# A change to a kernel

A Trainium2 kernel in raw Bass. Each change is traced through the code before it is run; then its result is given, and at the end why.

## The inputs

From the reference program:

~~~python
kernel_name = 'mk_seq_preln_d1_jaxref_r4_938cf9'
~~~

The reference program's inputs, by name, type and shape:

~~~text
L0_attn_hidden_states: float32 [8, 512, 512]
L0_attn_wq_a: float32 [384, 512]
L0_attn_q_norm_w: float32 [384]
L0_attn_wq_b: float32 [3072, 384]
L0_attn_wkv_a: float32 [192, 512]
L0_attn_kv_norm_w: float32 [128]
L0_attn_wkv_b: float32 [4096, 128]
L0_attn_wo: float32 [512, 2048]
L0_ffn_gate_w: float32 [512, 1536]
L0_ffn_up_w: float32 [512, 1536]
L0_ffn_down_w: float32 [1536, 512]
L0_ffn_gate_scale: float32 [1536]
L0_ffn_up_scale: float32 [1536]
L0_ffn_down_scale: float32 [512]
~~~

## The kernel

This version passes the check below. Parts that the changes do not touch are left out, as marked.

~~~python
from contextlib import ExitStack
import concourse.bass as bass
import numpy as np
from concourse import mybir
F32 = mybir.dt.float32
F16 = mybir.dt.float16
F8 = mybir.dt.float8e4
I32 = mybir.dt.int32
U16 = mybir.dt.uint16
ALU = mybir.AluOpType
ACT = mybir.ActivationFunctionType
AX_X = mybir.AxisListType.X
P = 128
B, S, H = 8, 512, 512
NH = 16
QL, KL = 384, 128
DN, DR, DV = 128, 64, 128
DQK = DN + DR
FF = 1536
NT = S // P
# ... lines 21 to 23 left out
HR = DR // 2
EPS_LN = 1e-5
EPS_RMS = 1e-6
XS = 2.0**6
WS = 2.0**8
QS = 2.0**6
# ... lines 30 to 32 left out
CS = 2.0**-7
# ... lines 34 to 37 left out
PROJ = 1.0 / (XS * WS)
# ... lines 39 to 44 left out
def chunk_of(i):
    return i - 1 if 1 <= i <= NC_HEADS else None
# ... lines 47 to 53 left out
N_CT = NH + 1
B_PLAIN = 2
N_DUO = NH // 2 - 1
# ... lines 57 to 65 left out
N_ROT = 2 * NT
# ... lines 67 to 72 left out
def build(nc, x, w_a, w_pe, w_nope, w_k, w_v, w_o, norm_cols, kv_norm_row, w_ffn,
          gate_scale, up_scale, down_scale, ident_d, cos_d, sin_d, out):
    ctx = ExitStack()
    with ctx:
        def sb(name, shape, dt):
            return ctx.enter_context(nc.sbuf_tensor(name, shape, dt))
        def sem(name):
            return ctx.enter_context(nc.semaphore(name))
# ... lines 81 to 93 left out
        bn = sb("bn", [P, NT, 6], F32)
        mv = sb("mv", [P, NT, 2], F32)
# ... lines 96 to 98 left out
        rs_t = sb("rs_t", [P, 8], F32)
# ... lines 100 to 139 left out
        CT = carve(o_misc + 4608, F16, 2, S)
# ... lines 141 to 144 left out
        KN, KPE = KRAW[:, :, 0:KL], KRAW[:, :, KL:KL + DR]
# ... lines 146 to 157 left out
        QPE = carve(o_qpe, F16, NH, NT, 2 * DR)
# ... lines 159 to 176 left out
        STG = carve(o_xt, F16, 2, NT, H)
        STG_FIRST = WFF[:, 3 * NK * FF - 2 * NT * H:].rearrange("p (a t h) -> p a t h", a=2, t=NT)
# ... lines 179 to 208 left out
        bank = [ctx.enter_context(nc.psum_tensor(f"bank{i}", [P, 512], F32)) for i in range(4, 8)]
        SC = ctx.enter_context(nc.psum_tensor("scores", [P, 4, 512], F32))
        BQ, BC, BO, BT = bank
# ... lines 212 to 214 left out
        VBANK_END = ((BQ[:, :], BC[:, :]), (SC[:, 0], SC[:, 1]))
        RBANK = (BO[:, :], BT[:, :])
        SETUP_KBANK = (BQ, BT, BC, BO)
        KBANK = (SC[:, 0], SC[:, 1], SC[:, 3], BO)
        QBANK = (BQ, BQ, SC[:, 2], BT)
        VBANK_LAST = (BQ, BC)
        VBANK_LATE = (BQ, SC[:, 2])
        DBANK = (BO, BT, BC)
        def order_of_duo(b, j):
            return b * (NH * NT) + 8 * j + (NT if j == N_DUO - 1 else 0)
        def order_of_head(b, h):
# ... lines 226 to 231 stand in the diff
        def by_act(b, i, t):
# ... lines 233 to 238 stand in the diff
            "ld_id", "ld_const", "ld_ncol", "ld_a", "ld_pe", "ld_k", "ld_v", "ld_x", "ld_res", "ld_dsc",
            "stored", "turn", "c_cols", "k_scaled", "ab_psum", "vo_psum", "w_hi", "w_lo", "ab_cp", "ab_hi", "ab_lo",
# ... lines 241 to 244 left out
            "qpp", "rot4", "rot", "qpeh", "qpel",
            "lat", "qap", "qah", "qal", "mxr", "shift",
            "sp", "ex", "ph", "pl", "den", "rden", "ctp", "cth", "ctl", "outp", "outr",
# ... lines 248 to 257 left out
        class Chain:
            def __init__(self, eng, name, base):
                self.eng, self.sem, self.base, self.n = eng, s[name], base, 0
            def add(self, ins):
                self.n += 1
                ins.then_inc(self.sem, 1)
            def wait(self):
                self.eng.wait_ge(self.sem, self.base + self.n)
# ... lines 266 to 289 left out
        def rot_first(first):
            return N_ROT_SETUP if first else N_ROT_FFN
# ... lines 292 to 313 left out
        def _(sp):
# ... lines 315 to 334 left out
            def rope_rows(i, par):
                if isinstance(i, int):
                    src = QPE[:, i].rearrange("p t d -> p (t d)")
                else:
                    src = QPE.rearrange("p h t d -> p (h t d)")[:, bass.ds(i * (NT * 2 * DR), NT * 2 * DR)]
                sp.sem_inc(s["turn"])
                sp.dma_start_transpose(Q1[:, par, :].rearrange("p (t q) -> p t q", t=NT), src).then_inc(q1_t[par], 16)
            def prob_rows_hi(g, par, half):
                two = slice(2 * half, 2 * half + 2)
                sp.wait_ge(s["ph"], NT * g + 2 * half + 2)
                sp.sem_inc(s["turn"])
                sp.dma_start_transpose(PT[:, par, 0, two].rearrange("p t k q -> p (t k) q"),
                                       PH[:, par, two, :].rearrange("p t k -> p (t k)")).then_inc(p_t[par][half], 16)
            def prob_rows_lo(g, par, half):
                two = slice(2 * half, 2 * half + 2)
                sp.wait_ge(s["pl"], 2 * g + half + 1)
                sp.sem_inc(s["turn"])
                sp.dma_start_transpose(PT[:, par, 1, two].rearrange("p t k q -> p (t k) q"),
                                       PL[:, par, two, :].rearrange("p t k -> p (t k)")).then_inc(p_t[par][half], 16)
            def head(i, base, par, ahead=True, first=False):
                g = base + i
                if ahead:
                    sp.wait_ge(s["sp"], NT * g + NT)
                    rope_rows(i + 2, par)
# ... lines 359 to 366 stand in the diff
                    sp.wait_ge(s["sp"], NT * (b * NH + i) + NT)
                    rope_rows(i + 2, i % 2)
                if i == 1:
                    sp.wait_ge(s["rot"], (b + 1) * 2 * N_ROT)
                    sp.sem_inc(s["turn"])
# ... lines 372 to 377 stand in the diff
                        late_blocks(b, N_DUO - 1)
                    prob_rows_lo(b * NH + i, i % 2, half)
# ... lines 380 to 383 left out
            def next_input(b):
                sp.wait_ge(s["qkv"], (b + 1) * 2 * NT)
                if isinstance(b, int) and b == 0:
                    sp.wait_ge(s["qpel"], N_ROT)
# ... lines 388 to 392 left out
            def turn_input(b, p, stg):
                sp.wait_ge(s["xs"], (b + 1) * 2 * NT)
                for half in range(2):
                    two = slice(2 * half, 2 * half + 2)
                    sp.sem_inc(s["turn"])
                    sp.dma_start_transpose(XT1[:, p, two].rearrange("p t k q -> p (t k) q"),
                                           stg[:, p, two, :].rearrange("p t h -> p (t h)")).then_inc(s["xt1"], 16)
# ... lines 400 to 427 left out
            def sums_of_blocks(j):
                sp.wait_ge(s["t_lo"], j + 1)
                sp.dma_start(w_duo[j, :, :, W_T1:W_T1 + 4], WVO[:, 2 * j:2 * j + 2].rearrange(
                    "p h a (m n) -> p h (a m) n", m=2)).then_inc(s["t_out"], 16)
            def early_blocks(b, j):
# ... lines 433 to 435 left out
                else:
                    sp.wait_ge(s["outp"], order_of_duo(b, j - 1) + N_EARLY)
                sp.dma_start(WB[:, :, 0:N_EARLY], w_duo[j, :, :, 0:N_EARLY]).then_inc(s["w_early"], 16)
            def late_blocks(b, j):
                if j > 0:
                    sp.wait_ge(s["outp"], order_of_duo(b, j - 1) + 8)
                sp.dma_start(WB[:, :, N_EARLY:], w_duo[j, :, :, N_EARLY:]).then_inc(s["w_late"], 16)
            def batch(b, last, first=False, plain=False, ahead=True):
                base = b * NH
                stg = STG_FIRST if first else STG
                for i in range(NH):
                    if i == 6:
                        sp.wait_ge(s["qpel"], (b + 1) * N_ROT)
                    if i == 1 and plain:
                        sp.wait_ge(s["rot"], (b + 1) * 2 * N_ROT)
                    if plain:
                        head(i, base, i % 2, ahead=i < NH - 2, first=first)
                    else:
                        duo_head(b, i)
                    if not plain:
                        if i >= 4 and i % 2 == 0:
                            early_blocks(b, i // 2 - 1)
                        elif 5 <= i < NH - 1:
                            late_blocks(b, i // 2 - 1)
# ... lines 460 to 474 stand in the diff
                        weight_chunk(chunk_of(i) + 2)
                if plain and not first:
                    sums_of_blocks(N_DUO - 1)
                sp.wait_ge(s["ctp"], (b + 1) * N_CT)
# ... lines 479 to 535 left out
        def _(pe):
# ... lines 537 to 569 left out
            def latent(which, t, setup=False):
                xt = (lambda p, k: XT[:, p, k, tile(t)]) if setup else (lambda p, k: XT1[:, p, t, k, :])
                c0, c1 = (0, QL) if which == "q" else (QL, NA)
                dst = latent_banks(setup)[which][t][:, 0:c1 - c0]
                for k in range(NK):
                    m = mul3(pe, dst, lambda p: xt(p, k), lambda p: WA[:, p, k, c0:c1], k == 0, k == NK - 1)
                m.then_inc(s["qkv"], 1)
# ... lines 577 to 626 left out
            def rotated_ahead(a, n):
                if n == 0:
                    for half in range(2):
                        pe.wait_ge(qt_t[half], a * 32 + 32)
                elif n > 1:
                    pe.wait_ge(s["rot4"], a * N_ROT + n - 1)
                rotated(a, n, RBANK[n % 2])
# ... lines 634 to 682 left out
            def values_by_halves(b, par, dsts, ready=(), halves=range(2)):
                for half in halves:
# ... lines 685 to 687 left out
                    cols, two = slice(2 * half * P, 2 * half * P + 2 * P), slice(2 * half, 2 * half + 2)
# ... lines 689 to 749 left out
                    mul3(pe, (OBANK_END if b >= B_PLAIN and not final else OBANK)[t], lambda p: CT[:, p, tile(t)], w, True, True).then_inc(s["outp"], 1)
# ... lines 751 to 777 left out
            def duo_late(b, j, last=False):
# ... lines 779 to 782 left out
                for x, w, bk, start in (LATE[1:] + LATE[:1]) if last else LATE:
                    if last:
                        pe.wait_ge(s["outr"], base + (4 if x == X_S3 else 3))
                    if x == X_O2:
                        pe.wait_ge(s["cth"], b * N_CT + min(2 * j + 4, 2 * N_DUO))
                        pe.wait_ge(s["ctl"], b * N_CT + min(2 * j + 4, 2 * N_DUO))
                    duo_product(j, x, w, DBANK[bk], start).then_inc(s["outp"], 2 if x == X_S3 else 1)
            def duo_step(b, i):
# ... lines 791 to 799 left out
                    duo_early(b, (i - 4) // 2, (1,) if i == 4 else (1, 2, 3))
                elif i >= 5:
# ... lines 802 to 811 stand in the diff
                    pe.wait_ge(s["ab_lo"], (pair * 2 + par + 2) // 4 * NQ)
                if ahead:
                    absorb(pair * 2 + par + 2, b * NH + pair * 2 + par + 2)
                if not first:
                    project_out(b, *before(pair, par))
            def attention(b, last, first):
# ... lines 818 to 820 left out
                rotated_ahead(b, rot_first(first))
                if first:
                    pe.wait_ge(s["ab_cp"], N_AB - N_AB_FIRST)
                pe.wait_ge(s["kt_t"], b * 32 + 32)
                scores(b, 0, 0)
# ... lines 826 to 838 stand in the diff
                    for i in range(2, NH - 2):
                        head_step(b, i // 2, i % 2, weights=True)
                else:
                    with pe.Fori(1, NH // 2 - 1) as pair:
                        head_step(b, pair, 0)
                        head_step(b, pair, 1)
# ... lines 845 to 897 left out
            def ffn(b, last, first):
# ... lines 899 to 939 left out
                def downs_by_tile(order):
                    for c, t in order:
# ... lines 942 to 944 left out
                        for p in range(2):
                            m = pe.matmul(SC[:, t, :], lhsT=FU[:, c % 4, p, tile(t)], rhs=WD[:, c, :], start=False,
# ... lines 947 to 949 left out
                def keep_warm(n, dst):
                    for _ in range(n):
                        pe.matmul(dst, lhsT=WG[:, 0, 0, :], rhs=WD[:, 0, :], start=True, stop=True)
# ... lines 953 to 959 stand in the diff
                    first_gates(0, (1, 0))
                    keep_warm(6, SC[:, 0])
                    for t in range(2, NT):
                        x_transposes(u, t, XN2)
                    keep_warm(3, SC[:, 0])
                    first_gates(1, (0, 1))
                else:
                    for t in range(NT):
                        if t == 2:
                            pe.wait_ge(s["outr"], (b + 1) * (NH * NT))
                            latent("k", 3)
# ... lines 971 to 1008 left out
        def _(act):
            def absorbed_hi(m):
                act.wait_ge(s["ab_psum"], m + 1)
                _, _, src, dst, scale = ab_step(m)
                act.activation(dst(0), by_head(src), ACT.Copy, scale=scale).then_inc(s["w_hi"], 1)
            def absorbed_copy(m):
# ... lines 1015 to 1017 left out
                _, _, src, _, scale = ab_step(m)
# ... lines 1019 to 1022 left out
            def absorbed_both(m):
                act.wait_ge(s["ab_psum"], m + 1)
                _, _, src, dst, scale = ab_step(m)
                act.activation(dst(0), by_head(src), ACT.Copy, scale=scale).then_inc(s["ab_hi"], 1)
                absorbed_copy(m)
            def output_hi(h):
                act.wait_ge(s["vo_psum"], h + 1)
                src, dst, scale = vo_step(h)
# ... lines 1031 to 1047 left out
            def x_hi(u, tiles=range(NT)):
                for t in tiles:
                    act.wait_ge(s["xtp"], u * NT + t + 1)
                    act.activation(XT[:, 0, :, tile(t)], SC[:, t, :].rearrange("p (k n) -> p k n", k=NK), ACT.Copy,
                                   scale=XS).then_inc(s["xth"], 1)
            def latent(a, i, setup=False):
                which, t = latents_order(setup)[i]
                n, raw = (QL, QN[:, t, :]) if which == "q" else (KL, KRAW[:, t, :])
                src = latent_banks(setup)[which][t]
                act.wait_ge(s["qkv"], a * (2 * NT) + (i + 1))
                if not (setup and i == 0):
                    act.wait_ge(s["ssq"], a * (2 * NT) + i)
                col = 0 if which == "q" else 1
                act.activation(JUNK[:, 0:n], src[:, 0:n], ACT.Square, scale=float(PROJ / np.sqrt(n)),
                               accum_out=ss[:, t, col:col + 1]).then_inc(s["ssq"], 1)
                act.activation(raw, src[:, 0:QL if which == "q" else KL + DR], ACT.Copy).then_inc(s["lat"], 1)
# ... lines 1064 to 1127 left out
            def probs_divided(b, i):
# ... lines 1129 to 1137 left out
                for t in range(NT):
# ... lines 1139 to 1146 left out
                    else:
                        act.activation(PH[:, par, t, :], exps(i)[:, t, :], ACT.Copy,
                                       scale=rden_duo[:, par, t:t + 1]).then_inc(s["ph"], 1)
                        act.activation(exps(i)[:, t, :], exps(i)[:, t, :], ACT.Copy,
                                       scale=rden_duo[:, par, t:t + 1]).then_inc(s["nm"], 1)
                    if t == 0 and i >= 2:
                        context_hi(b, i - 2)
            def head_step(i, base, par, chunk=None, weights=False):
                g = base + i
                if weights:
                    output_hi(i)
                probs(g, par, False)
                if chunk is not None:
                    round_half(chunk)
                    round_rest(chunk)
                qa_hi(g + 2, par)
            def sum_hi(j):
                act.wait_ge(s["t_sum"], 10 * (j + 1))
                act.wait_ge(s["outp"], (NH + 2 * j + 2) * NT)
                act.wait_ge(s["t_plain"], 16 * 3 * (j + 1))
                act.activation(WVO[:, 2 * j].rearrange("p a n -> p (a n)"), T32.rearrange("p m n -> p (m n)"),
                               ACT.Copy).then_inc(s["t_hi"], 1)
            def context_hi(b, i):
                j = i // 2
                act.wait_ge(s["cth"], b * N_CT + i + 1)
                if i % 2 == 0:
                    act.wait_ge(s["outp"], b * (NH * NT) + max(0, 8 * j - 8))
                    act.activation(XP[j % 2][:, 0, X_E1], BC[:, 0:HB], ACT.Copy, scale=1.0 / NS).then_inc(s["x_hi"], 1)
                else:
# ... lines 1176 to 1181 stand in the diff
                    act.wait_ge(s["qpel"], (b + 1) * N_ROT)
                    act.wait_ge(s["pl"], 2 * (b * NH + STG_STEPS[0]))
                else:
                    act.wait_ge(s["xs"], b * 2 * NT + 2 * t)
                act.activation(STG[:, 0, t, :], XN[:, t, :], ACT.Copy).then_inc(s["xs"], 1)
            def attention(b, last, first, plain):
# ... lines 1188 to 1190 left out
                if not plain:
# ... lines 1192 to 1208 left out
                if not plain:
                    rot_hi(b, N_ROT_FFN)
                if first:
                    round_half(0)
                    round_rest(0)
                    for i in range(2, NH - 2):
                        head_step(i, base, i % 2, chunk=chunk_of(i), weights=True)
# ... lines 1216 to 1225 stand in the diff
                        qa_hi(base + i + 2, i % 2)
                        if i in STG_STEPS and not last:
                            next_rows_hi(b, STG_STEPS.index(i))
                for k in range(2):
# ... lines 1230 to 1232 left out
                    if plain:
                        probs(base + i, k, False)
                    else:
                        probs(base + i, k, False, halves_landed(b, i), (b, i - 2))
                    if first and k == 0:
# ... lines 1238 to 1243 stand in the diff
                    round_half(chunk_of(NH - 1))
                    round_rest(chunk_of(NH - 1))
# ... lines 1246 to 1254 stand in the diff
                x_hi(b + 1, (2, 3))
                latent(b + 1, 2 * NT - 1)
            def ffn(b, last, first):
                def tanh(c):
                    par = c % 2
                    act.wait_ge(s["gu"], 2 * (b * NF + c) + 1)
                    act.activation(TH[:, par, :], GBANK(c)[:, :], ACT.Tanh, scale=gsc[:, c:c + 1]).then_inc(s["th"], 1)
                def fused_hi(c):
# ... lines 1263 to 1265 left out
                    act.activation(FU[:, c % 4, 0, :], FT[:, c % 2, :], ACT.Copy).then_inc(s["fh"], 1)
# ... lines 1267 to 1272 left out
                for c in range(NF):
                    n = c - 1 - CHUNK_ROT
                    chunk = ffn_chunk(c) if first else None
# ... lines 1276 to 1300 left out
            def rope_weights_hi(j):
                act.activation(WPE[:, 0, j, :], g_pe[:, j, :], ACT.Copy,
                               scale=ncol[:, j:j + 1]).then_inc(s["w_hi"], 1)
# ... lines 1304 to 1326 left out
        def _(dve):
            def split_lo(dst, src, scale, hi):
                return dve.scalar_tensor_tensor(out=dst, in0=src, scalar=scale, in1=hi, op0=ALU.mult, op1=ALU.subtract)
# ... lines 1330 to 1400 left out
            def next_norm(b, part):
                done = (0, 2, 4, 9, 15)[part]
                ch = Chain(dve, "ln1_chain", b * LN1_N + done)
                if part < 2:
                    dve.wait_ge(s["ld_x"], b * 32 + 32)
                    for k in (2 * part, 2 * part + 1):
                        ch.add(dve.bn_stats(bn[:, k, :], XN[:, k, :]))
                    ch.wait()
                elif part == 2:
                    ch.add(dve.memset(rs_t[:, 0:NT], 0.0))
                    for k in range(NT):
                        ch.add(dve.bn_aggr(mv[:, k, :], bn[:, k, :]))
                    ch.wait()
                else:
                    rsqrt(ch, mv[:, :, 1], NT, EPS_LN, range(0, 6) if part == 3 else range(6, RSQRT_OPS), out=rs_x[:],
                          scale=XS)
                assert done + ch.n == (2, 4, 9, 15, LN1_N)[part]
            def next_rows(b, t):
                if t == 0:
                    dve.wait_ge(s["ln1_chain"], (b + 1) * LN1_N)
                dve.tensor_scalar(XN[:, t, :], XN[:, t, :], mv[:, t, 0:1], rs_x[:, t:t + 1], ALU.subtract,
                                  ALU.mult).then_inc(s["x32"], 1)
# ... lines 1423 to 1431 left out
            def setup_roots(col, first=0, end=RSQRT_OPS):
# ... lines 1433 to 1435 left out
                rsqrt(ch, ss[:, :, col], NT, EPS_RMS, range(first, end), at=col * NT, out=rs_s[:, :, col],
                      scale=QS * PROJ)
# ... lines 1438 to 1447 left out
            def rot_products(a, n, src):
                t = n % NT
                dve.wait_ge(s["qpp"], a * N_ROT + n + 1)
                if n >= 2:
                    dve.wait_ge(s["rot"], a * 2 * N_ROT + 2 * n - 2)
                pair = src.rearrange("p (h d two) -> p h d two", d=HR, two=2)
                for m, tab in enumerate((cosT, sinT)):
                    r = dve.tensor_tensor(
                        TRG[:, n % 2, m].rearrange("p (h d two) -> p h d two", d=HR, two=2), pair,
                        tab[:, t, :].unsqueeze(1).unsqueeze(3).broadcast_to((P, NH // 2, HR, 2)), ALU.mult)
                r.then_inc(s["rot4"], 1)
            def rot_lo(a, n):
# ... lines 1460 to 1462 left out
                hi, lo = (slice(DR * o, DR * o + DR) for o in (t % 2, 1 - t % 2))
# ... lines 1464 to 1467 left out
            def absorbed_lo(m):
                _, _, src, dst, scale = ab_step(m)
# ... lines 1470 to 1497 left out
            def qa_lo(g, par):
                dve.wait_ge(s["qah"], g + 1)
                split_lo(QA[:, par, 1, :], BQ[:, :], QDOWN, QA[:, par, 0, :]).then_inc(s["qal"], 1)
            def maxima(g):
                for t in range(NT):
                    dve.wait_ge(s["sp"], NT * g + t + 1)
                    dve.tensor_reduce(mx[:, t:t + 1], SC[:, t, :], AX_X, ALU.max).then_inc(s["mxr"], 1)
                    dve.wait_ge(s["mxr"], NT * g + t + 1)
                    dve.tensor_scalar(shift[:, t:t + 1], mx[:, t:t + 1], -EXP_SCALE, LN_BOOST, ALU.mult,
                                      ALU.add).then_inc(s["shift"], 1)
            def sums_of_head(g, par, to=rden):
                dve.wait_ge(s["ex"], NT * g + NT)
                dve.tensor_scalar(dsum[:], esum[:, par, :], KS * VS * CS, None, ALU.mult).then_inc(s["den"], 1)
                dve.wait_ge(s["den"], sums_done(g))
                dve.reciprocal(to[:], dsum[:]).then_inc(s["rden"], 1)
# ... lines 1513 to 1521 stand in the diff
                done = g * NT if g < B_PLAIN * NH else order_of_head(g // NH, g % NH)
                if t == 0:
                    dve.wait_ge(s["rden"], sums_done(g))
                    if g >= B_PLAIN * NH:
                        dve.wait_ge(s["outr"], done)
                dve.wait_ge(s["outp"], done + t + 1)
                dve.scalar_tensor_tensor(out=XR[:, t, :], in0=banks[t], scalar=by[:, t:t + 1],
                                         in1=XR[:, t, :], op0=ALU.mult, op1=ALU.add).then_inc(s["outr"], 1)
            def reciprocals(b, i, halves=range(2)):
                g, par = b * NH + i, i % 2
                for half in halves:
                    two = slice(2 * half, 2 * half + 2)
                    dve.wait_ge(s["ex"], NT * g + 2 * half + 2)
                    for t in (2 * half, 2 * half + 1):
                        dve.tensor_scalar(dsum_duo[:, par, t:t + 1], esum[:, par, t:t + 1], 1.0 / NS, None,
                                          ALU.mult).then_inc(s["dsn"], 1)
                    dve.wait_ge(s["dsn"], ((b - B_PLAIN) * (2 * N_DUO) + i) * 4 + 2 * half + 2)
                    dve.reciprocal(rden_duo[:, par, two], dsum_duo[:, par, two]).then_inc(s["rdn"], 1)
            def context_rows(b, i):
                n, j, par = b * N_CT + i, i // 2, i % 2
                dve.wait_ge(s["ctp"], n + 1)
# ... lines 1543 to 1574 left out
            def add_last(b, k, done):
                dve.wait_ge(s["outp"], order_of_duo(b, N_DUO - 1) + (10 if k in (4, 5) else k + 1))
# ... lines 1577 to 1581 left out
            def duo_step(b, i):
# ... lines 1583 to 1597 left out
                    context_lo(b, i - 2)
                if i >= 4 and i % 2 == 0:
# ... lines 1600 to 1611 stand in the diff
                    next_norm(b, part)
                context(n - 1, slice(0, S))
                if rot is not None:
                    rot_lo(b, rot)
                if i == 1:
                    dve.wait_ge(s["ld_res"], b * 16 + 16)
                for t in range(NT):
                    add_out(g - 1, t)
                if ahead:
                    qa_lo(g + 2, par)
                if part in (2, 3):
                    next_norm(b, part + 1)
                if chunk is not None:
                    clip_chunk(chunk)
                    join_chunk(chunk)
            def attention(b, last, first):
                base = b * NH
                n0 = rot_first(first)
                rot_products(b, n0, RBANK[n0 % 2])
                maxima(base)
                if first:
                    rot_lo(0, NT)
                if b >= B_PLAIN:
# ... lines 1635 to 1649 stand in the diff
                        dve.wait_ge(s["t_out"], 16 * N_DUO)
                    duo_step(b, 1)
                    rot_products(b, N_ROT - 1, RBANK[(N_ROT - 1) % 2])
                start = 4 if first else 3
                for i in range(2, NH - 2):
                    part = i - start if 0 <= i - start < 4 and not last else None
                    if b >= B_PLAIN:
# ... lines 1657 to 1665 stand in the diff
                ch = Chain(dve, "ln_chain", u * LN_N)
                d = order_of_duo(b, N_DUO - 1)
                def residual(t):
                    if t == 0:
                        dve.wait_ge(s["rden"], sums_done(g))
                    dve.wait_ge(s["outp"], d + (5, 6, 11, 12)[t])
                    dve.wait_ge(s["outr"], d + (4, 4, 10, 10)[t])
                    dve.scalar_tensor_tensor(out=XR[:, t, :], in0=LAST_OUT[t], scalar=rden_end[:, t:t + 1],
                                             in1=XR[:, t, :], op0=ALU.mult, op1=ALU.add).then_inc(s["outr"], 1)
# ... lines 1675 to 1677 left out
                def norm(half):
                    two = (2 * half, 2 * half + 1)
                    ch.wait()
                    for t in two:
                        ch.add(dve.bn_aggr(mv[:, t, :], bn[:, t, :]))
                    ch.wait()
# ... lines 1684 to 1691 left out
                add_block(b, N_DUO - 2, 1, BQ)
                context_lo(b, NH - 4)
                duo_adds(b, N_DUO - 2, (2, 3))
                maxima(g)
                context_rows(b, NH - 3)
                context_lo(b, NH - 3)
# ... lines 1698 to 1709 stand in the diff
                residual(1)
# ... lines 1711 to 1718 stand in the diff
                residual(2)
                x_lo(u, (0,))
# ... lines 1721 to 1726 left out
            def last_of_attention(b, first):
                g, u, n = b * NH + NH - 1, b + 1, b * N_CT + NH - 1
# ... lines 1729 to 1751 left out
                        add_out(g - 2, t)
                if first:
# ... lines 1754 to 1760 stand in the diff
                    add_out(g - 1, t, OBANK if b < B_PLAIN else OBANK_END)
                sums_of_head(g, 1)
# ... lines 1763 to 1769 stand in the diff
                    duo_adds(b, N_DUO - 1, (4, 5, 6, 7))
                    half_context(1)
# ... lines 1772 to 1776 left out
                for t in range(NT):
                    if t < NT - 1:
# ... lines 1779 to 1788 stand in the diff
                dve.wait_ge(s["pl"], (b + 1) * 2 * NH)
                layer_norm(XN2, XR)
                x_lo(u)
            def ffn(b, last, first):
                def tile_step(c):
                    n, par = b * NF + c, c % 2
                    dve.wait_ge(s["th"], n + 1)
                    dve.scalar_tensor_tensor(out=GT[:, par, :], in0=TH[:, par, :], scalar=1.0, in1=GBANK(c)[:, :],
                                             op0=ALU.add, op1=ALU.mult).then_inc(s["gt"], 1)
# ... lines 1798 to 1801 left out
                    dve.scalar_tensor_tensor(out=FT[:, par, :], in0=UBANK(c)[:, :], scalar=usc[:, c:c + 1],
                                             in1=GT[:, par, :], op0=ALU.mult, op1=ALU.mult).then_inc(s["ft"], 1)
                for c in range(NF):
                    made = ffn_made(c) if first else None
                    chunk = ffn_chunk(c) if first else None
# ... lines 1807 to 1820 left out
                    ahead = 1 <= b < B - 2
# ... lines 1822 to 1876 left out
        def _(pool):
# ... lines 1878 to 1883 left out
                pool.tensor_tensor(rq[:, :, 0], by_cos[:, :, 0], by_sin[:, :, 1], ALU.subtract).then_inc(s["rot"], 1)
                pool.tensor_tensor(rq[:, :, 1], by_sin[:, :, 0], by_cos[:, :, 1], ALU.add).then_inc(s["rot"], 1)
            def keys_rotate(a):
                pool.wait_ge(s["lat"], (a + 1) * 2 * NT)
                kc = Chain(pool, "k_chain", a * 6)
                pair = KPE.rearrange("p t (d two) -> p t d two", two=2)
# ... lines 1890 to 1915 left out
            def absorbed_rest(m):
# ... lines 1917 to 1919 left out
                pool.tensor_tensor(dst(1), by_head(WST[:, m % 4, :]), dst(0), ALU.subtract).then_inc(s["ab_lo"], 1)
            def next_norm(b, t, stg):
                n = b * 2 * NT + 2 * t
                if t == 0:
                    pool.wait_ge(s["ln1_chain"], (b + 1) * (9 + RSQRT_OPS))
                    pool.sem_inc(s["turn"])
                pool.tensor_scalar(XN[:, t, :], XN[:, t, :], mv[:, t, 0:1], rs_x[:, t:t + 1], ALU.subtract,
                                   ALU.mult).then_inc(s["x32"], 1)
                pool.wait_ge(s["x32"], b * NT + t + 1)
                pool.sem_inc(s["turn"])
                pool.tensor_copy(stg[:, 0, t, :], XN[:, t, :]).then_inc(s["xs"], 1)
                pool.wait_ge(s["xs"], n + 1)
                pool.tensor_tensor(stg[:, 1, t, :], XN[:, t, :], stg[:, 0, t, :], ALU.subtract).then_inc(s["xs"], 1)
            def next_rows_lo(b, t):
# ... lines 1934 to 1940 stand in the diff
                def step(to, x, y, op, after):
# ... lines 1942 to 1947 stand in the diff
                    pool.wait_ge(s["t_hi"], j)
                    pool.wait_ge(s["t_lo"], j)
                step(t1, half(e, 0, 1), half(e, 0, 0), ALU.subtract, 0)
                step(t4, half(e, 1, 1), half(e, 1, 0), ALU.subtract, 0)
                step(t1, t1, t4, ALU.add, 2)
# ... lines 1953 to 1962 stand in the diff
                pool.tensor_tensor(flat(1), T32.rearrange("p m n -> p (m n)"), flat(0), ALU.subtract).then_inc(s["t_lo"], 1)
            def head_divided(b, i):
# ... lines 1965 to 1967 left out
                for t in (NT - 2, NT - 1) if i < N_TWO else (NT - 1,):
                    pool.tensor_tensor(exps(i)[:, t, :], exps(i)[:, t, :], rden_duo[:, par, t:t + 1].broadcast_to((P, S)),
                                       ALU.mult).then_inc(s["nm3"], 1)
# ... lines 1971 to 1974 left out
                for half in range(2):
# ... lines 1976 to 1980 left out
                    pool.tensor_tensor(PL[:, par, two, :], exps(i)[:, two, :], PH[:, par, two, :],
                                       ALU.subtract).then_inc(s["pl"], 1)
# ... lines 1983 to 1986 left out
            def rotated_halves(a, n):
                half, t = n // NT, n % NT
                heads = slice(half * 8, half * 8 + 8)
                hi, lo = (slice(DR * o, DR * o + DR) for o in (t % 2, 1 - t % 2))
# ... lines 1991 to 2003 left out
            def context_sums(b, j):
                k, n = (b - B_PLAIN) * (5 * N_DUO) + 5 * j, b * N_CT + 2 * j
                def step(to, x, y, op, after):
                    if after:
                        pool.wait_ge(s["x_sum"], k + after)
                    pool.tensor_tensor(to, x, y, op).then_inc(s["x_sum"], 1)
# ... lines 2010 to 2015 left out
            def context_sums_rest(b, j):
                k = (b - B_PLAIN) * (5 * N_DUO) + 5 * j
                pool.wait_ge(s["outp"], b * (NH * NT) + max(0, 8 * j - 8))
# ... lines 2019 to 2022 left out
                pool.tensor_tensor(XP[j % 2][:, 1, X_S3:], X32[:, X_S3:], XP[j % 2][:, 0, X_S3:],
                                   ALU.subtract).then_inc(s["x_lo"], 1)
            def attention(b, last, first, plain):
# ... lines 2026 to 2028 left out
                rotate(b, rot_first(first))
                start = 7
                stg = STG_FIRST if first else STG
                for i in range(NH):
                    if plain:
                        head(base + i, i % 2)
                    elif i < 2 * N_DUO:
                        head_divided(b, i)
# ... lines 2037 to 2046 stand in the diff
                    if first and 1 <= i < NC_HEADS - 1:
# ... lines 2048 to 2060 stand in the diff
                for c in range(NF):
                    n = c - CHUNK_ROT
                    if first and ffn_made(c) is not None:
# ... lines 2064 to 2067 left out
                    pool.tensor_tensor(FU[:, c % 4, 1, :], FT[:, c % 2, :], FU[:, c % 4, 0, :],
                                       ALU.subtract).then_inc(s["fl"], 1)
# ... lines 2070 to 2078 left out
            pool.tensor_tensor(g_k, g_k, g_kn.unsqueeze(1).broadcast_to((P, NH, KL)), ALU.mult).then_inc(s["k_scaled"], 1)
# ... lines 2080 to 2110 left out
    def add(name, a):
        a = np.ascontiguousarray(a)
        arrays[name] = a
        args.append(nc.dram_tensor(name, a.shape, mybir.dt.from_np(a.dtype), kind="ExternalInput").ap())
# ... lines 2115 to 2139 left out
~~~

## The check

Each version is built for the chip and then run in the instruction-level simulator with its race detector on. The run must end, and the outputs must be finite and agree with the reference within bounds. A version can fail by a data race, a semaphore race, a deadlock, NaN or inf, wrong values, a read of memory that it has not written, or a refusal by the build. The simulator fills memory that was never written with NaN and refuses most reads of bytes that still belong to an earlier tile.

## Change 1, to the kernel above

~~~diff
--- before.py
+++ after.py
@@ -226,6 +226,7 @@
             return b * (NH * NT) + (8 * (N_DUO - 1) if h == NH - 2 else (NH - 1) * NT)
         N_TWO = 3
         STG_STEPS = (4, 6, 8, 10)
+        ROWS_PLAIN = {7: (0,), 9: (1, 2), 11: (3,)}
         TURN_STEPS = {7: (0, 0), 9: (1, 0), 11: (0, 1), 12: (1, 1)}
         def by_pool(b, i, t):
             return (b - B_PLAIN) * (2 * N_DUO + N_TWO) + (2 * i + t - 1 if i < N_TWO else i + N_TWO + 1)
@@ -233,6 +234,8 @@
             return (b - B_PLAIN) * (6 * N_DUO - N_TWO) + (2 * i if i < N_TWO else 3 * i - N_TWO) + t + 1
         def halves_landed(b, i):
             return (b * (NH // 2) + i // 2) * 32
+        def half_cols(half):
+            return slice(2 * half * P, 2 * half * P + 2 * P)
         def any_bank(n):
             return SC[:, n, :] if n < 4 else bank[n - 4][:, :]
         s = {n: sem(n) for n in (
@@ -359,8 +362,11 @@
                 if first and i == 0:
                     sp.wait_ge(s["qpel"], N_ROT_SETUP)
                 prob_rows_hi(g, par, 0)
+                if i == 0:
+                    prob_rows_hi(g, par, 1)
                 prob_rows_lo(g, par, 0)
-                prob_rows_hi(g, par, 1)
+                if i > 0:
+                    prob_rows_hi(g, par, 1)
                 prob_rows_lo(g, par, 1)
             def duo_head(b, i):
                 if i < NH - 2:
@@ -372,6 +378,12 @@
                 if i >= 2:
                     sp.wait_ge(s["ctp"], b * N_CT + i - 1)
                     sp.sem_inc(s["turn"])
+                if i == 0:
+                    prob_rows_hi(b * NH, 0, 0)
+                    prob_rows_hi(b * NH, 0, 1)
+                    prob_rows_lo(b * NH, 0, 0)
+                    prob_rows_lo(b * NH, 0, 1)
+                    return
                 for half in range(2):
                     prob_rows_hi(b * NH + i, i % 2, half)
                     if half and i == NH - 1:
@@ -460,15 +472,18 @@
                     elif not first:
                         if i < N_DUO:
                             plain_blocks(i)
-                        if i >= 4 and i % 2 == 0:
-                            sums_of_blocks(i // 2 - 2)
+                        if i >= 5 and i % 2:
+                            sums_of_blocks((i - 5) // 2)
                     if i == (0 if plain else 1) and not first:
                         sp.wait_ge(s["stored"], b * (16 * NT))
                         sp.dma_start(XR, xb[bass.ds(b, 1)].rearrange("a p t d -> (a p) t d")).then_inc(s["ld_res"], 16)
                     if plain and i == (2 if first else 1):
                         next_input(b)
-                    if plain and i in (11, 12):
+                    if first and i in (11, 12):
                         turn_input(b, i - 11, stg)
+                    elif plain and i == 12:
+                        turn_input(b, 0, stg)
+                        turn_input(b, 1, stg)
                     if not plain and not last and i in TURN_STEPS:
                         turn_input_part(b, *TURN_STEPS[i])
                     if first and 1 <= i <= NC_HEADS - 2:
@@ -802,10 +817,12 @@
                     duo_late(b, (i - 5) // 2)
             def before(pair, par):
                 return (pair, 0) if par else (pair - 1, 1)
-            def head_step(b, pair, par, first=False, ahead=True, weights=False):
+            def head_step(b, pair, par, first=False, ahead=True, weights=False, rot=None):
                 if weights:
                     output_weights(pair * 2 + par)
                 scores(b, pair, par)
+                if rot is not None:
+                    rotated_ahead(b, rot)
                 if not first:
                     values(b, *before(pair, par))
                 if weights and (pair * 2 + par + 2) % 4 == 0:
@@ -826,13 +843,14 @@
                 absorb(2, base + 2)
                 if b >= B_PLAIN:
                     duo_step(b, 1)
-                for n in range(rot_first(first) + 1, N_ROT):
-                    rotated_ahead(b, n)
+                    rotated_ahead(b, N_ROT - 1)
+                elif first:
+                    rotated_ahead(b, N_ROT - 2)
                 if b >= B_PLAIN:
                     for i in range(2, NH - 2):
                         duo_step(b, i)
                 else:
-                    head_step(b, 0, 1)
+                    head_step(b, 0, 1, rot=N_ROT - 1)
                 if b >= B_PLAIN:
                     pass
                 elif first:
@@ -953,7 +971,7 @@
                 if last:
                     pe.wait_ge(s["ph"], B * NH * NT)
                     pe.wait_ge(s["outr"], order_of_duo(b, N_DUO - 1) + 6)
-                    keep_warm(8, SC[:, 2])
+                    keep_warm(4, SC[:, 2])
                     for t in range(2):
                         x_transposes(u, t, XN2)
                     keep_warm(3, SC[:, 3])
@@ -1176,6 +1194,11 @@
                     x = slice(X_O1, X_O2 + 1)
                     act.activation(XP[j % 2][:, 0, x], BC[:, :].rearrange("p (m n) -> p m n", m=2), ACT.Copy,
                                    scale=1.0 / NS).then_inc(s["x_hi"], 1)
+            def end_context_hi(n, cols, src, read):
+                act.wait_ge(s["ctp"], n + 1)
+                act.wait_ge(s["cth"], n)
+                act.wait_ge(s["outp"], read)
+                act.activation(CT[:, 0, cols], src[:, cols], ACT.Copy, scale=CS).then_inc(s["cth"], 1)
             def next_rows_hi(b, t):
                 act.wait_ge(s["x32"], b * NT + t + 1)
                 if t == 0:
@@ -1216,10 +1239,10 @@
                 elif plain:
                     for i in range(2, NH - 2):
                         head_step(i, base, i % 2)
-                        if i >= 3 and i % 2:
-                            sum_hi((i - 3) // 2)
-                        if 7 <= i < 7 + NT:
-                            next_rows_hi(b, i - 7)
+                        if i >= 4 and i % 2 == 0:
+                            sum_hi(i // 2 - 2)
+                        for t in ROWS_PLAIN.get(i, ()):
+                            next_rows_hi(b, t)
                 else:
                     for i in range(2, NH - 2):
                         probs_divided(b, i)
@@ -1238,6 +1261,15 @@
                         output_hi(NH - 1)
                         round_half(chunk_of(i))
                         round_rest(chunk_of(i))
+                    if plain and not first and k == 0:
+                        sum_hi(N_DUO - 2)
+                    if not first and k == 1:
+                        n, d = b * N_CT + 2 * N_DUO, order_of_head(b, 2 * N_DUO) if b >= B_PLAIN else (b * NH + NH - 2) * NT
+                        if last:
+                            for half in range(2):
+                                end_context_hi(n + half, half_cols(half), BQ, d)
+                        else:
+                            end_context_hi(n, slice(0, S), BQ, d)
                     if not last:
                         latent(b + 1, k)
                 if first:
@@ -1246,9 +1278,19 @@
                 elif plain:
                     sum_hi(N_DUO - 1)
                 if last:
+                    for half in range(2):
+                        end_context_hi(n + 2 + half, half_cols(half), VBANK_END[1][half], d + 2 + 2 * half)
                     x_hi(b + 1)
                     return
-                for i in range(2, 2 * NT - 2):
+                latent(b + 1, 2)
+                if not first and plain:
+                    end_context_hi(n + 1, half_cols(0), VBANK_LAST[0], d + 2)
+                latent(b + 1, 3)
+                if not first and not plain:
+                    end_context_hi(n + 1, half_cols(0), VBANK_LATE[0], d + 2)
+                if not first:
+                    end_context_hi(n + 2, half_cols(1), (VBANK_LAST if plain else VBANK_LATE)[1], d + 4)
+                for i in range(4, 2 * NT - 2):
                     latent(b + 1, i)
                 x_hi(b + 1, (0, 1))
                 latent(b + 1, 2 * NT - 2)
@@ -1513,9 +1555,10 @@
             def sums_done(g):
                 b, i = g // NH, g % NH
                 return g + 1 if b < B_PLAIN else B_PLAIN * NH + (b - B_PLAIN) * 2 + i - 2 * N_DUO + 1
-            def context(n, cols, src=BC):
+            def context(n, cols, src=BC, hi=True):
                 dve.wait_ge(s["ctp"], n + 1)
-                dve.tensor_scalar(CT[:, 0, cols], src[:, cols], CS, None, ALU.mult).then_inc(s["cth"], 1)
+                if hi:
+                    dve.tensor_scalar(CT[:, 0, cols], src[:, cols], CS, None, ALU.mult).then_inc(s["cth"], 1)
                 dve.wait_ge(s["cth"], n + 1)
                 split_lo(CT[:, 1, cols], src[:, cols], CS, CT[:, 0, cols]).then_inc(s["ctl"], 1)
             def add_out(g, t, banks=OBANK, by=rden):
@@ -1600,12 +1643,16 @@
                     duo_adds(b, (i - 4) // 2, (1,) if i == 4 else (1, 2, 3))
                 elif i >= 5:
                     duo_adds(b, (i - 5) // 2, (4, 5, 6, 7))
-            def head_step(i, b, par, ahead=True, chunk=None, part=None, weights=False, rot=None):
+            def head_step(i, b, par, ahead=True, chunk=None, part=None, weights=False, rot=None, turned=None, row=None):
                 g, n = b * NH + i, b * N_CT + i
                 if chunk is not None:
                     round_chunk(chunk)
                 maxima(g)
+                if turned is not None:
+                    rot_products(b, turned, RBANK[turned % 2])
                 sums_of_head(g - 1, 1 - par)
+                if row is not None:
+                    next_rows(b, row)
                 if weights:
                     output_lo(i)
                 if part in (0, 1, 2):
@@ -1635,15 +1682,14 @@
                     reciprocals(b, 0)
                     qa_lo(base + 2, 0)
                 else:
-                    rot_products(b, n0 + 1, RBANK[(n0 + 1) % 2])
+                    if first:
+                        rot_products(b, n0 + 1, RBANK[(n0 + 1) % 2])
                     qa_lo(base + 2, 0)
-                    if first:
-                        rot_products(b, n0 + 2, RBANK[n0 % 2])
                     rot_lo(b, n0)
                 if first:
-                    head_step(1, b, 1, chunk=chunk_of(1), rot=n0 + 1)
+                    head_step(1, b, 1, chunk=chunk_of(1), rot=n0 + 1, turned=N_ROT - 1)
                 elif b < B_PLAIN:
-                    head_step(1, b, 1)
+                    head_step(1, b, 1, turned=N_ROT - 1)
                     rot_lo(b, N_ROT - 1)
                 else:
                     if b == B_PLAIN:
@@ -1657,9 +1703,8 @@
                         duo_step(b, i)
                         continue
                     head_step(i, b, i % 2, chunk=chunk_of(i) if first else None, part=part,
-                              weights=first, rot=N_ROT - 1 if first and i == 2 else None)
-                    if not first and 7 <= i < 7 + NT:
-                        next_rows(b, i - 7)
+                              weights=first, rot=N_ROT - 1 if first and i == 2 else None,
+                              row=i - 7 if not first and 7 <= i < 7 + NT else None)
             def end_of_attention(b):
                 g, u, n = b * NH + NH - 1, b + 1, b * N_CT + NH - 1
                 cols = [slice(2 * half * P, 2 * half * P + 2 * P) for half in range(2)]
@@ -1698,12 +1743,12 @@
                 sums_of_head(g - 1, 0)
                 dve.wait_ge(s["ctp"], n + 1)
                 for half in range(2):
-                    context(n - 1 + half, cols[half], BQ)
+                    context(n - 1 + half, cols[half], BQ, hi=False)
                 duo_adds(b, N_DUO - 2, (4, 5, 6, 7))
                 for t in range(NT):
                     add_out(g - 1, t, OBANK_END)
                 duo_adds(b, N_DUO - 1, (0,))
-                context(n + 1, cols[0], VBANK_END[1][0])
+                context(n + 1, cols[0], VBANK_END[1][0], hi=False)
                 duo_adds(b, N_DUO - 1, (1, 2, 3))
                 sums_of_head(g, 1, rden_end)
                 residual(0)
@@ -1711,8 +1756,8 @@
                 add_last(b, 6, 6)
                 stats(0)
                 stats(1)
+                context(n + 2, cols[1], VBANK_END[1][1], hi=False)
                 add_last(b, 7, 6)
-                context(n + 2, cols[1], VBANK_END[1][1])
                 norm(0)
                 add_last(b, 4, 8)
                 add_last(b, 5, 4)
@@ -1754,7 +1799,7 @@
                     clip_chunk(chunk_of(NH - 2))
                     join_chunk(chunk_of(NH - 2))
                 sums_of_head(g - 1, 0)
-                context(n - 1, slice(0, S), BQ)
+                context(n - 1, slice(0, S), BQ, hi=first)
                 if b >= B_PLAIN:
                     duo_adds(b, N_DUO - 2, (4, 5, 6, 7))
                 for t in range(NT):
@@ -1763,7 +1808,7 @@
                 if first:
                     round_chunk(chunk_of(NH - 1))
                 half_context = lambda half: context(n + half, slice(2 * half * P, 2 * half * P + 2 * P),
-                                                    (VBANK_LAST if b < B_PLAIN else VBANK_LATE)[half])
+                                                    (VBANK_LAST if b < B_PLAIN else VBANK_LATE)[half], hi=first)
                 if b >= B_PLAIN:
                     duo_adds(b, N_DUO - 1, (0, 1, 2, 3))
                     half_context(0)
@@ -1779,10 +1824,13 @@
                         add_out(g, t + 1)
                     dve.wait_ge(s["outr"], g * NT + t + 1)
                     ch.add(dve.bn_stats(bn[:, t, :], XR[:, t, :]))
+                    if t == NT - 2:
+                        ch.wait()
+                        for k in range(NT - 1):
+                            ch.add(dve.bn_aggr(mv[:, k, :], bn[:, k, :]))
+                ch.add(dve.memset(rs_t[:, 0:NT], 0.0))
                 ch.wait()
-                ch.add(dve.memset(rs_t[:, 0:NT], 0.0))
-                for t in range(NT):
-                    ch.add(dve.bn_aggr(mv[:, t, :], bn[:, t, :]))
+                ch.add(dve.bn_aggr(mv[:, NT - 1, :], bn[:, NT - 1, :]))
                 ch.wait()
                 rsqrt(ch, mv[:, :, 1], NT, EPS_LN)
                 assert ch.n == LN_N
@@ -1934,7 +1982,7 @@
                 pool.wait_ge(s["x32"], b * NT + t + 1)
                 pool.wait_ge(s["xs"], b * 2 * NT + 2 * t + 1)
                 pool.tensor_tensor(STG[:, 1, t, :], XN[:, t, :], STG[:, 0, t, :], ALU.subtract).then_inc(s["xs"], 1)
-            def block_sums(j):
+            def block_sums(j, part):
                 k, e, o = 10 * j, WVO[:, 2 * j], WVO[:, 2 * j + 1]
                 half = lambda v, p, n: v[:, p, n * HB:(n + 1) * HB]
                 t1, t2, t3, t4 = (T32[:, m] for m in range(4))
@@ -1942,6 +1990,12 @@
                     if after:
                         pool.wait_ge(s["t_sum"], k + after)
                     pool.tensor_tensor(to, x, y, op).then_inc(s["t_sum"], 1)
+                if part == 1:
+                    step(t2, half(o, 0, 1), t1, ALU.subtract, 3)
+                    step(t2, t2, half(o, 1, 1), ALU.add, 7)
+                    step(t4, half(o, 0, 0), t2, ALU.subtract, 8)
+                    step(t4, t4, half(o, 1, 0), ALU.add, 9)
+                    return
                 if j == 0:
                     pool.wait_ge(s["w_lo"], N_W + NH)
                 else:
@@ -1953,10 +2007,6 @@
                 step(t3, half(o, 0, 1), half(e, 0, 1), ALU.subtract, 0)
                 step(t4, half(o, 1, 1), half(e, 1, 1), ALU.subtract, 3)
                 step(t3, t3, t4, ALU.add, 5)
-                step(t2, half(o, 0, 1), t1, ALU.subtract, 3)
-                step(t2, t2, half(o, 1, 1), ALU.add, 7)
-                step(t4, half(o, 0, 0), t2, ALU.subtract, 8)
-                step(t4, t4, half(o, 1, 0), ALU.add, 9)
             def block_sums_lo(j):
                 pool.wait_ge(s["t_hi"], j + 1)
                 flat = lambda h: WVO[:, 2 * j + h].rearrange("p a n -> p (a n)")
@@ -2037,10 +2087,10 @@
                     else:
                         last_heads(b, i)
                     if plain and not first and i >= 2:
-                        if i % 2 == 0:
-                            block_sums(i // 2 - 1)
-                        else:
-                            block_sums_lo(i // 2 - 1)
+                        j = i // 2 - 1
+                        if i % 2 == 0 and j > 0:
+                            block_sums_lo(j - 1)
+                        block_sums(j, i % 2)
                     if i == 0 and plain:
                         for n in range(rot_first(first) + 1, N_ROT):
                             rotate(b, n)
@@ -2048,13 +2098,15 @@
                         join_chunk(chunk_of(i))
                     if first and i == NC_HEADS:
                         join_chunk(chunk_of(i - 1))
-                    if plain and 0 <= i - start < NT:
-                        if first:
-                            next_norm(b, i - start, stg)
-                        else:
-                            next_rows_lo(b, i - start)
+                    if first and 0 <= i - start < NT:
+                        next_norm(b, i - start, stg)
+                    if plain and not first:
+                        for t in ROWS_PLAIN.get(i, ()):
+                            next_rows_lo(b, t)
                     if not plain and not last and i in STG_STEPS:
                         next_rows_lo(b, STG_STEPS.index(i))
+                if plain and not first:
+                    block_sums_lo(N_DUO - 1)
             def ffn(b, last, first):
                 if not last:
                     keys_rotate(b + 1)
~~~

### Trace

1. Hunks in order.
- Tables `ROWS_PLAIN` and `half_cols`.
- SP: at head 0 the P transposes go hi, hi, lo, lo (`ph`, `pl`, `p_t`, PT), with an early `return` in `duo_head`. `sums_of_blocks` moves to odd i≥5. `turn_input` for later plain batches moves to i==12.
- PE: `rotated_ahead` of rotation 7 moves into head step 1 (RBANK, `rot4`). `keep_warm` goes from 8 to 4 (SC[:,2]).
- ACT: new `end_context_hi` (CT[:,0], BQ/BC/SC, `ctp`, `cth`, `outp`). `sum_hi` and row steps are rescheduled. Latents 2 and 3 interleave with the new contexts.
- DVE: `context(..., hi)`, `turned`, `row`, layer norm aggregated in two pieces.
- Pool: `block_sums` in two parts, its lo delayed, and rows by `ROWS_PLAIN`.

2. P transposes at head 0. Each half of `p_t[par][half]` still gets two increments of 16. `prob_rows_hi(g, par, 1)` waits `ph` ≥ 4g+4, which ACT reaches without help from SP. `lo` half 0 now stands behind hi half 1, and PE's half 0 merely lands later. `lo` half 1 waits `pl` ≥ 2g+2, supplied by Pool from PH and the exps. The calls use the same queue, so transposes stay on one stream. The early `return` skips only the printed loop; lines 380 to 383 are left out.

3. Rotations. With `N_ROT` 8, DVE's old calls give n0=5 for the first batch and n0=6 otherwise. After: first batch PE issues 6, then 7 in `head_step(b, 0, 1, rot=N_ROT - 1)`; plain non-first issues 7 there; b≥2 issues 7 after `duo_step(b, 1)`. DVE has 6 under `if first:` and 7 as `turned`. Each number is made once.
 Could there be a cycle? PE's rotation 7 waits `rot4` ≥ 8a+6, given by `rot_products` 5. DVE reaches 7 after `maxima` of head 1, which needs scores 1, issued by PE before rotation 7. Pool stands in `rotate(b, 7)` at i=0, after `head(base)`; SP stands at i==1 on `rot`, after head 0's rows. Neither feeds scores 1 by a printed line. BT is next overwritten by projecting head 0, whose CT comes from DVE's `context(n - 1)` after `turned`. Closed.

4. `block_sums`, batch 1. At Pool i=2, part 0 of j=0 adds six to `t_sum`; i=3 part 1 adds four, giving 10. ACT at i=4 runs `sum_hi(0)`, waiting `t_sum` ≥ 10; Pool at i=4 runs `block_sums_lo(0)` on `t_hi` ≥ 1, then part 0 of j=1. A middle trip: i=9 finishes j=3 at 40, ACT's i=10 converts it.
 Last: i=15 finishes j=6 at 70. ACT has `sum_hi(5)` at k=0 and `sum_hi(6)` after the loop; Pool has lo(5) at i=14 and lo(6) after the loop. SP sends j=0 at i=5 through j=5 at i=15, then 6. T32 is overwritten only after the preceding lo in Pool's order plus the `t_hi` and `t_lo` waits. `sum_hi(6)` wants `outp` ≥ (16+14)·4 = 120, heads through 13 of batch 1, so it does not wait on head 15. Closed.

5. Rows for batch 1. DVE makes rows 0 to 3 at i=7 to 10. ACT takes row 0 at 7, rows 1 and 2 at 9, row 3 at 11. ACT's row 2 waits `xs` ≥ 8b+4, so Pool must finish row 1's lo at its own i=9; Pool's `head(base+9)` uses probabilities ACT has already made. Pool's rows 1 and 2 interleave with ACT's. SP turns both planes at i=12 after `xs` ≥ 8(b+1). No cycle.

6. Layer norm count: four stats, three aggregates, one memset, one aggregate: nine, as before (4+1+4). `ch.wait()` stands before the first aggregates and before the last, so bn and mv are ordered. The assert on `LN_N` holds.

7. `cth` has two incrementing engines. For b=1, n=b·17+14: ACT waits `cth` ≥ n, increments, and DVE's `context(n - 1, ..., hi=False)` (its n being index 15) waits the same index plus one. ACT covers indices 14, 15, 16; 17 in total equals `N_CT`. In the last batch ACT covers 14, 15, 16, 17 in halves and DVE uses 14, 15, 16, 17 too. The first batch keeps `hi=first` on DVE and ACT has `not first`. No wait can be met by a wrong increment, as each new one waits for its predecessor.

8. Reuse of CT. For b=1, d=(16+14)·4: head 13 fully projected before index 14 is written. Index 15 writes columns 0:256 and waits d+2, tiles 0 and 1 of head 14; index 16 waits d+4. For b≥2, d=64b+48, head 14's outputs are 49 to 52, and the same offsets hold. DVE's lo pass reads CT[:,0] before PE's product that uses CT[:,1], so `outp` also covers that reader, provided PE's left-out wait covers `ctl`.

9. Can waiting for 64b+48 deadlock? It needs all of duo 5. DVE stands at context 14 before `duo_adds(b, N_DUO - 2, (4, 5, 6, 7))`. `duo_late` in its printed part waits only `cth` and `ctl` ≥ 17b+14, already given by heads 0 to 13; its last form needs only 3 or 4 adds. Lines 779 to 782 and the PE tail are left out, but no printed line makes late products wait for the late adds. Likewise ACT's latents 2 and 3 ahead of contexts need `qkv` in a PE order that is left out; for plain and late cases the placement differs in step with VBANK_LAST and VBANK_LATE. No cycle is shown.

10. PSUM in the last batch. Both halves of context 14 lie in BQ. DVE keeps `dve.wait_ge(s["ctp"], n + 1)`, both halves, before reading. ACT's first half waits only `ctp` ≥ n+1, its own half. Could PE still write half 1? ACT also waits `outp` ≥ d, the end of duo 5; whether PE issues that after both halves is in left-out lines. DVE's order, context 14 then the late adds of duo 5, suits values first.

11. A second question there: after index 14, ACT reads BQ[:,256:512] while DVE's `split_lo` reads BQ[:,0:256]. Nothing orders these two. The Trainium skill's PSUM page says two engines in one bank and quadrant collide, reads against reads included, so on silicon this is a real hazard. In terms of bytes they are disjoint reads with no write between them, and the check's data-race rule needs unordered accesses to the same memory. Whether the detector counts two reads of one bank is not settled by any printed line. The second pair is safe: VBANK_END[1] is SC[:,0] and SC[:,1].

12. Remaining: `end_context_hi` is an ACT Copy from PSUM to F16 SBUF with a constant scale, legal and the same product as DVE's multiply by `CS`. `keep_warm` only shortens dummy work. `n` and `d` are set at k==1 before their later uses.

13. Weighing: counts, orders and reuse all close. The riskiest access is ACT's half-by-half read of BQ in the last batch, first against PE's half 1 (held by `outp` ≥ d if PE's order is as DVE's suggests), then against DVE's read of the other half. If anything fails, it is a bank conflict there; a hang from the hidden PE order comes next. With no unordered write shown, the forecast is a pass, with that reservation.

Verdict before the run: it passes the check (chance of passing: 64 in 100).

### Result

The version failed with a data race.

~~~text
PsumBankConflict: PSUM bank conflict (core 0): Activation READ(bank4) and the earlier DVE READ(bank4) both use PSUM bank 0, partitions 0-31, and nothing orders them: the earlier instruction is DVE instruction #3470 and engine Activation is only synchronized with DVE instructions through #3467.
Prior Instruction I-26257 : DVE TensorScalarPtr wait:S[cth]>=134 out=[dt.float16@arena_set+15104:[[54528, 128], [1, 256]]] in=[dt.float32@bank4_set:[[512, 128], [1, 256]], 0.0078125, dt.float16@arena_set+14592:[[54528, 128], [1, 256]]] op0=AluOpType.mult reverse0=False op1=AluOpType.subtract reverse1=False apply_transpose=False is_tensor_scalar_addr=False is_scalar_tensor_tensor=True is_tensor_tensor_scan=False negate_second_output=False  update:S[ctl]++1
Current Instruction I-19030 : ACT Activation wait:S[outp]>=496 out=[dt.float16@arena_set+14848:[[54528, 128], [1, 256]]] in=[dt.float32@bank4_set+256:[[512, 128], [1, 256]], 0, 0.0078125, 0] func=ActivationFunctionType.Copy  update:S[cth]++1
~~~

## Trying a fix

Step 11 found it: in batch 7, DVE's `split_lo` for context 14 waits `cth` ≥ 134, while ACT's second BQ read waits `outp` ≥ 496; no wait orders the two in bank4. DVE must await both ACT halves, `cth` ≥ 135, before reading BQ. The other pairs of halves use separate banks.

~~~diff
--- before.py
+++ after.py
@@ -1743,4 +1743,5 @@
                 sums_of_head(g - 1, 0)
                 dve.wait_ge(s["ctp"], n + 1)
+                dve.wait_ge(s["cth"], n + 1)
                 for half in range(2):
                     context(n - 1 + half, cols[half], BQ, hi=False)
~~~

With n = 134 the new wait is `cth` ≥ 135, reached only after both ACT reads of BQ, so DVE's two reads follow them. ACT's second half needs `ctp` ≥ 135, which DVE already awaits, and the same `outp` ≥ 496 as the first half; no printed wait forms a cycle. No count changes. The remaining risk is a later conflict in the last batch's tail, where some PE lines are left out. Chance of passing: 85 in 100.

The patched version passed the check.

The patched version passed, so the run confirms the order on BQ in the check; it was not run on a chip. The patch cures the fault: DVE's reads now follow both ACT copies. It gives up only the overlap of DVE's first read with ACT's second copy, which was the conflict. The moved contexts were not tested alone. PE's order around these lines rests on left-out code.

## Why change 1 failed

The deciding rule is in the message and in the Trainium skill's PSUM page: two engines in one bank and quadrant collide, ScalarE read with VectorE read included, at disjoint columns.

In the kernel before the change, `context` put both reads on DVE, so no second engine read this context out of the bank.

By that page a chip would be harmed too where the two reads overlap in time: error 1004, and colliding readers mostly get wrong data. This kernel on a chip: not run.

The trace in hindsight. Step 11 found the exact pair and the right page, then set it aside: "the check's data-race rule needs unordered accesses to the same memory". It leaned on a comparison of bytes, though it left open whether the detector counts two reads of one bank. The message settles that it does: for PSUM the unit is bank and quadrant, so disjoint columns could not close it. Step 13 then says "counts, orders and reuse all close", although step 11 had not closed.

Step 7's "No wait can be met by a wrong increment" holds for counting. But ACT's second copy waits on an increment that ACT itself makes, and that same increment releases DVE; the step did not check what order this gives between the two engines.

Step 10's doubt, that ACT's first copy waits only for its own half's `ctp`, remains in the patched version. The run reported no conflict with PE there; the order itself rests on left-out PE lines.

To carry over. When some accesses to a PSUM bank move to another engine, check order by bank and quadrant, counting read against read and disjoint columns. A semaphore step that releases the second engine while the first still has a read of that bank and quadrant to come leaves a conflict, unless another wait orders the two reads.
